# A change to a kernel

A Trainium2 kernel in raw Bass. Each change is traced through the code before it is run; then its result is given, and at the end why.

## The inputs

From the reference program:

~~~python
kernel_name = 'mk_prb_d2_jaxref_r4_7cb4f4'
~~~

The reference program's inputs, by name, type and shape:

~~~text
L0_attn_input_sequence: float32 [2, 2048, 256]
L0_attn_steps_raw: float32 [64]
L0_attn_G_raw: float32 [64]
L0_attn_A_raw: float32 [64]
L0_attn_B_mat: float32 [64, 256, 2]
L0_attn_C_mat: float32 [256, 64, 2]
L0_attn_D_vec: float32 [256]
L0_ffn_weights: float32 [256, 256]
L0_ffn_scale: float32 [256]
L0_ffn_bias: float32 [256]
L1_attn_W_qkv: float32 [256, 768]
L1_attn_b_qkv: float32 [768]
L1_attn_W_out: float32 [256, 256]
L1_attn_b_out: float32 [256]
L1_ffn_ln1_w: float32 [256]
L1_ffn_ln2_w: float32 [256]
L1_ffn_wqkv: float32 [384, 256]
L1_ffn_wo: float32 [256, 256]
L1_ffn_gate_w: float32 [8, 256]
L1_ffn_w13: float32 [8, 1024, 256]
L1_ffn_w2: float32 [8, 256, 512]
~~~

## The kernel

This version passes the check below. Parts that the changes do not touch are left out, as marked.

~~~python
from contextlib import ExitStack
import concourse.bass as bass
from concourse import mybir
ALU = mybir.AluOpType
ACT = mybir.ActivationFunctionType
AX = mybir.AxisListType
F32 = mybir.dt.float32
F32R = mybir.dt.float32r
BF16 = mybir.dt.bfloat16
ds = bass.ds
P = 128
B, L, D = 2, 2048, 256
# ... lines 13 to 15 left out
BT = TPB * P
# ... lines 17 to 24 left out
HEADS, HD = 16, 16
GH = 4
NG = HEADS // GH
NGB = B * NG
KV = 4
VW = 32
PAIRS = GH // 2
PROD_Q = (0, 0, 1)
PROD_K = (0, 1, 0)
NPROD = len(PROD_Q)
HALF = P // 2
DOTS = NPROD * HD
SLOPED = 4
NAUG = (2 * SLOPED + 2) * HEADS * L // P
MASKED = -1e30
NE, FFN = 8, 512
FT = FFN // P
SCALE = HD ** -0.5
class Chain:
    def __init__(self, eng, sem):
        self.eng, self.sem, self.start, self.n = eng, sem, 0, 0
# ... lines 46 to 48 left out
    def settle(self):
        self.eng.wait_ge(self.sem, self.start + self.n)
# ... lines 51 to 56 left out
def front(nc, A, M):
    with ExitStack() as ctx:
        def sb(name, shape, dt=F32):
            return ctx.enter_context(nc.sbuf_tensor(name, shape, dt))
        def sem(name):
            return nc.alloc_semaphore(name)
# ... lines 63 to 84 left out
        AHEAD = 2 * KD
# ... lines 86 to 88 left out
        def _(sp):
# ... lines 90 to 93 left out
            with sp.Fori(0, NBLK // 2) as ip:
                for s in range(2):
                    sp.wait_ge(s_xfree, ip * 2 + (s + 1))
                    sp.dma_start(x_in[s][:, :, :], x_d[:, ds((ip * 2 + s) * TPB, TPB), :]).then_inc(s_x[s], 16)
# ... lines 98 to 104 left out
        def _(act):
# ... lines 106 to 111 left out
            with act.Fori(0, NBLK // 2) as ip:
                for s in range(2):
# ... lines 114 to 116 left out
                    for k in range(KD):
                        act.wait_ge(s_tr, blk * KD + (AHEAD + k + 1))
                        nc.scalar.activation(xnT[:, k, ds(blk * BT, BT)], tr[k][:, :], ACT.Copy).then_inc(s_xnT, 1)
# ... lines 120 to 125 left out
        def _(pe):
            pe.sem_inc(s_tr, AHEAD)
# ... lines 128 to 144 left out
        def _(dve):
# ... lines 146 to 199 left out
            with dve.Fori(0, NBLK // 2) as ip:
                ch.enter(ip, 2 * (2 * TPB + 1))
                for s in range(2):
# ... lines 203 to 215 left out
                    dve.wait_ge(s_tr, blk * KD + (AHEAD - KD))
# ... lines 217 to 227 left out
        M[name] = ctx.enter_context(nc.sbuf_tensor("m_" + name, shape, F32))
    M["s_mid_weights"] = nc.alloc_semaphore("mid_weights_loaded")
def recurrence(nc, A, M):
    f1, f2, pw, r1, r2 = M["f1"], M["f2"], M["pw"], M["r1"], M["r2"]
    with ExitStack() as ctx:
        def sb(name, shape, dt=F32):
            return ctx.enter_context(nc.sbuf_tensor(name, shape, dt))
# ... lines 235 to 251 left out
        def _(sp):
            sp.dma_start(aug[:, :], A["c_aug"]).then_inc(s_aug, 16)
            for dst, src in ((M["c_mat"][:, :], A["c_mat"]),
# ... lines 255 to 263 left out
                with nc.allow_non_contiguous_dma(reason="a vector, one feature per partition"):
                    sp.dma_start(dst, src).then_inc(M["s_mid_weights"], 16)
            sp.dma_start(M["bv"][:, :], A["b_qkv"][2 * D:3 * D].partition_broadcast(P)).then_inc(M["s_mid_weights"], 16)
            sp.wait_ge(s_augr, 1)
            sp.dma_start(M["aug_d"].rearrange("r h t -> (r h t)").rearrange("(p n) -> p n", p=P),
# ... lines 269 to 271 left out
        def _(dve):
# ... lines 273 to 275 left out
            with dve.Fori(0, CHUNK - 1) as i:
                ch.enter(i, 4)
                p1, p2 = f1v[:, :, ds(i, 1)], f2v[:, :, ds(i, 1)]
                n1, n2 = f1v[:, :, ds(i + 1, 1)], f2v[:, :, ds(i + 1, 1)]
# ... lines 280 to 306 left out
            with dve.Fori(0, CHUNK // 4) as i4:
                ch.enter(i4, 8)
                for o in range(4):
                    yi = y[:, :, 1:, ds(i4 * 4 + o, 1)].rearrange("p b c o -> p b (c o)")
                    ch.did(v.scalar_tensor_tensor(yi, g1[:, :, 0:NCH - 1], r1[:, ds(i4 * 4 + o, 1)], yi,
                                                  ALU.mult, ALU.add))
                ch.settle()
                for o in range(4):
                    yi = y[:, :, 1:, ds(i4 * 4 + o, 1)].rearrange("p b c o -> p b (c o)")
                    ch.did(v.scalar_tensor_tensor(yi, g2[:, :, 0:NCH - 1], r2[:, ds(i4 * 4 + o, 1)], yi,
                                                  ALU.mult, ALU.add))
            ch.leave(CHUNK // 4)
def middle(nc, A, M):
    with ExitStack() as ctx:
        def sb(name, shape, dt=F32):
            return ctx.enter_context(nc.sbuf_tensor(name, shape, dt))
        def sem(name):
            return nc.alloc_semaphore(name)
# ... lines 325 to 345 left out
        va = sb("m_va", [P, TPB, HEADS, VW])
        vb = sb("m_vb", [P, TPB, KV, VW])
        NS = 7
        xf = [sb(f"m_xf{i}", [P, BT]) for i in range(2)]
        rots = [sb(f"m_rot{i}", [P, BT]) for i in range(2)]
        part = [sb(f"m_part{m}", [P, 2, BT], F32R) for m in range(NS)]
# ... lines 352 to 354 left out
        s_c, s_f, s_fs = sem("mid_cy_ready"), sem("mid_ffn_ready"), sem("mid_ffn_scaled")
# ... lines 356 to 371 left out
        va_d = M["va_d"].rearrange("(n p) c -> p n c", p=P)
        vb_d = M["vb_d"].rearrange("(n p) c -> p n c", p=P)
# ... lines 374 to 376 left out
        def run(eng, alone, both):
            alone()
            with eng.Fori(0, NBLK // 2 - 1) as ip:
# ... lines 380 to 387 left out
        def _(pool):
# ... lines 389 to 391 left out
            nc.gpsimd.memset(va[:, :, :, HD:HD + 1], 1.0)
            nc.gpsimd.memset(vb[:, :, :, HD:HD + 1], 1.0).then_inc(s_zero, 1)
            with pool.Fori(0, NBLK // 2) as ip:
                for s in range(2):
                    blk = ip * 2 + s
                    pool.wait_ge(s_x1, blk + 1)
                    pool.dma_start(x_in[s][:, :, :], x_d[:, ds(blk * TPB, TPB), :]).then_inc(s_x[s], 16)
        @block.sync
        def _(sp):
            for free in (*s_pst, *s_st, s_vst):
                sp.sem_inc(free, 16)
            with sp.Fori(0, NBLK // 2) as ip:
                b = ip // 2
                for s in range(2):
# ... lines 406 to 408 left out
                    sp.dma_start(x1_d[:, ds(blk * TPB, TPB), :], x1[s][:, :, :]).then_inc(s_st[s], 16)
                    sp.dma_start(xn_d[:, ds(blk * TPB, TPB), :], xn2[s][:, :, :]).then_inc(s_st[s], 16)
                    for m in range(NS):
                        if m == 4:
                            sp.wait_ge(s_va, blk * 2 + 1)
                            sp.dma_start(va_d[:, ds(blk * TPB, TPB), :],
# ... lines 415 to 419 left out
                        else:
                            dram, row, n = M["kb_d"], b * (KV * HD), KV * HD
                        sp.dma_start(dram[:, ds(row, n), ds(tok, BT)].rearrange("a f t -> f a t"),
                                     part[m][0:n, :, :].bitcast(F32)).then_inc(s_pst[m], 16)
                    sp.wait_ge(s_va, blk * 2 + 2)
                    sp.dma_start(vb_d[:, ds(blk * TPB, TPB), :],
# ... lines 426 to 432 left out
        def _(pe):
            def first_products(ip, s):
                blk = ip * 2 + s
                for k in range(KD):
                    pe.matmul(ps[k][:, :], c_mat[:, k * P:(k + 1) * P], y[:, ds(blk * BT, BT)],
                              start=True, stop=True).then_inc(s_c, 1)
                for k in range(KD):
                    for c in range(KD):
                        ins = pe.matmul(ps[2 + k][:, :], w_sgn[:, c, k * P:(k + 1) * P],
                                        xnT[:, c, ds(blk * BT, BT)], start=(c == 0), stop=(c == KD - 1))
# ... lines 443 to 466 left out
            def features(n, w, at, m, src):
                for c in range(KD):
                    ins = pe.matmul(ps[BANK[n % 4]][0:m, :], w[:, c, at:at + m], src[:, c, :],
                                    start=(c == 0), stop=(c == KD - 1))
                ins.then_inc(s_pr, 1)
            def values(n, w, at, m, src, tiles):
                for i, j in enumerate(tiles):
                    for c in range(KD):
                        ins = pe.matmul(ps[BANK[n % 4]][:, i * m:(i + 1) * m], src[:, c, j * P:(j + 1) * P],
                                        w[:, c, at:at + m], start=(c == 0), stop=(c == KD - 1))
# ... lines 477 to 485 left out
            def both(ip, s, more, ahead):
# ... lines 487 to 498 left out
                values(4, wa, 2 * D, D, xT, (0, 1))
                pe.wait_ge(s_lo, blk * NS + 2)
                values(5, wa, 2 * D, D, xT, (2, 3))
# ... lines 502 to 514 left out
                features(10, wb, 2 * D, KV * HD, hT)
                features(11, wb, 2 * D + KV * HD, KV * HD, hT)
# ... lines 517 to 521 left out
                values(12, wb, 2 * D + 2 * KV * HD, KV * HD, hT, range(TPB))
# ... lines 523 to 525 left out
        def _(act):
# ... lines 527 to 558 left out
            def both(ip, s, more, ahead):
                blk = ip * 2 + s
                def high(m):
                    n = P if m < 6 else KV * HD
# ... lines 563 to 567 left out
                    if m < 4:
                        sc.activation(part[m][:, 0, :], ps[BANK[m]][:, :], ACT.Identity,
                                      bias=ba[:, m:m + 1]).then_inc(s_hi, 1)
                    else:
                        sc.activation(part[m][0:n, 0, :], xf[(s * NS + m) % 2][0:n, :], ACT.Copy).then_inc(s_hi, 1)
# ... lines 573 to 590 left out
        def _(dve):
# ... lines 592 to 597 left out
            ch.did(v.tensor_scalar(w_sgn[:, :, :], w_raw[:, :, :], 0.0, 2.0, ALU.is_ge, ALU.mult))
# ... lines 599 to 601 left out
            def form_u(ip, s):
                blk = ip * 2 + s
                for k in range(KD):
                    dve.wait_ge(s_fs, blk * KD + (k + 1))
                    ch.did(v.tensor_scalar(fs[:, k, :], f[:, k, :], -CLIP, CLIP, ALU.max, ALU.min))
                    dve.wait_ge(s_c, blk * KD + (k + 1))
                    ch.did(v.scalar_tensor_tensor(u[:, k, :], xnT[:, k, ds(blk * BT, BT)], cols[:, k, 0:1],
# ... lines 609 to 651 left out
            def both(ip, s, more, ahead):
                blk, b = ip * 2 + s, ip // 2
                tok = (ip % 2) * (2 * BT) + s * BT
                def low(m):
                    n = P if m < 6 else KV * HD
                    high = part[m][0:n, 0, :].bitcast(F32)
                    dve.wait_ge(s_hi, blk * NS + (m + 1))
                    if m < 4:
                        ins = v.scalar_tensor_tensor(part[m][:, 1, :], ps[BANK[m]][:, :], ba[:, m:m + 1], high,
                                                     ALU.add, ALU.subtract)
                    else:
                        ins = v.tensor_tensor(part[m][0:n, 1, :], xf[(s * NS + m) % 2][0:n, :], high, ALU.subtract)
                    ins.then_inc(s_lo, 1)
                def rope(m):
                    rot = rots[m % 2]
                    i = (s * NS + m) % 2
                    n = P if m < 6 else KV * HD
# ... lines 669 to 671 left out
                    ch.did(v.tensor_tensor(xf[i][0:n, :], ps[BANK[a % 4]][0:n, :], cos[0:n, ds(tok, BT)], ALU.mult))
                    v.tensor_tensor(rot[0:n, :], ps[BANK[r % 4]][0:n, :], sin[0:n, ds(tok, BT)],
# ... lines 674 to 687 left out
                for q in range(2):
                    dve.wait_ge(s_pr, blk * 13 + (5 + q))
                    for i in range(2):
                        ins = v.tensor_tensor(
                            va[:, 2 * q + i, :, 0:HD],
                            ps[BANK[q]][:, i * D:(i + 1) * D].rearrange("p (h c) -> p h c", c=HD),
                            bv[:, :].rearrange("p (h c) -> p h c", c=HD), ALU.add)
# ... lines 695 to 708 left out
                v.tensor_copy(vb[:, :, :, 0:HD].rearrange("p j h c -> p (j h) c"),
                              ps[BANK[0]][:, 0:TPB * KV * HD].rearrange("p (n c) -> p n c", c=HD)).then_inc(s_pd, 1)
# ... lines 711 to 718 left out
            both(NBLK // 2 - 1, 0, True, False)
            both(NBLK // 2 - 1, 1, False, False)
STEPS = 2 * NGB
QB = 512
NQB = L // QB
KT = L // P
WIDE = 512
RING = 7
# ... lines 727 to 733 stand in the diff
def columns(qb, kt):
    return max(0, kt * P - qb * QB)
# ... lines 736 to 741 stand in the diff
    pe = dve = act = 0.0
    ring, out = [], []
    reduced, opened, exped, copied = {}, {}, {}, {}
    m = s = v = n = r = 0
    def free(k):
        return max([ring[len(ring) + j - RING] for j in range(k) if len(ring) + j >= RING] + [0.0]) + after_free
    def rows_ready():
        at = r // NQB * NMX + LAST_MAX[r % NQB]
        return reduced[at] + 1.4 if at in reduced else 1e9
    for step in range(-1, 3):
        work = []
        cap = {"max": (step + 1) * NMX + LEAD, "score": (step + 1) * NSP, "value": (step + 1) * NGR,
               "turn": (step + 1) * NQB, "rows": (step + 1) * NQB + AHEAD}
        while True:
# ... lines 756 to 758 left out
            if s < cap["score"] and s - PAIRS * v < NPB // 2:
                can["score"] = max(free(2), opened.get(s // NSP * NQB + SCORES[s % NSP][0], 1e9))
            if v < cap["value"] and PAIRS * (v + 1) <= s:
                qb, kt, _ = SCORES[PAIRS * (v % NGR)]
                block = v // NGR * NQB + qb
                can["value"] = max(exped[PAIRS * v + 1],
                                   copied.get(block - 1, 1e9) if kt == 0 and block else 0.0) + after_free
# ... lines 766 to 772 left out
            first = min(can.values())
            fill = sorted((dve if k == "max" else act, k) for k in ("max", "score")
# ... lines 775 to 777 left out
            elif fill:
                what = fill[0][1]
            else:
                what = min(can, key=can.get)
            at = can[what]
            late = load if at > pe + 0.03 else 0.0
            if what == "max":
                work.append((what, m - step * NMX))
                qb, p, qt, k0, w = MAXES[m % NMX]
                pe = at + late + max(0.2, w / 2400 + issue) + (mask if k0 + w == (qt + 1) * P else 0)
                for j in range(2):
                    dve = max(dve, pe + drain) + 0.04 + w / 960
                    ring.append(dve)
                reduced[m] = dve
                m += 1
            elif what == "score":
# ... lines 794 to 804 stand in the diff
                qb, kt, _ = SCORES[PAIRS * (v % NGR)]
                pe = at + 0.14 + 4 * (QB - columns(qb, kt)) / 2400
                if kt == 4 * qb + 3:
                    act = max(act, pe + drain + 0.1) + 0.53
                    copied[v // NGR * NQB + qb] = act
                v += 1
            elif what == "turn":
                work.append((what, n - step * NQB))
                pe = at + 0.45
# ... lines 814 to 816 left out
            else:
                work.append((what, r - step * NQB))
                pe = at + 0.3
# ... lines 820 to 824 left out
    first = [(what, k - (NMX if what == "max" else NQB)) for what, k in out[0]]
    last = [(what, k) for what, k in out[2] if not (what == "max" and k >= NMX or what == "rows" and k >= NQB)]
    return first, out[2], last
def slot_table(work):
    at, held = {}, []
    for what, n in work:
        if what in ("max", "score"):
            at[what, n] = len(held)
            held += [(what, 2 * n), (what, 2 * n + 1)]
        elif what in ("turn", "rows"):
            at[what, n] = len(held)
            held.append((what, n))
    return at, held
def attention(nc, A, M):
    with ExitStack() as ctx:
        def sb(name, shape, dt=F32):
            return ctx.enter_context(nc.sbuf_tensor(name, shape, dt))
        def sem(name):
            return nc.alloc_semaphore(name)
        ps, ident = M["ps"], M["ident"]
# ... lines 845 to 854 stand in the diff
        mrow = [sb(f"a_mrow{i}", [2 * 2 * PAIRS, QB], F32R) for i in range(2)]
        o_sb = [sb(f"a_o{i}", [P, QB]) for i in range(2)]
        rec = sb("a_rec", [P, 4, GH])
        o_row = [sb(f"a_orow{i}", [P, 4, GH * HD]) for i in range(2)]
        zeros = sb("a_zeros", [P, 4, D])
        ps_o = ps[RING]
        s_c, s_zs = sem("att_consts_loaded"), sem("att_zeros_stored")
        s_q = [sem(f"att_operands_loaded{i}") for i in range(5)]
        s_v = [sem(f"att_values_loaded{i}") for i in range(5)]
        s_mt = sem("att_max_pair_scored")
        s_md = sem("att_max_tile_reduced")
        s_top = sem("att_row_maxima")
        s_hi = sem("att_max_high_part")
        s_mp = sem("att_max_parts_ready")
        s_rt = sem("att_max_rows_turned")
        s_re = sem("att_max_rows_copied")
# ... lines 871 to 876 stand in the diff
        s_te = sem("att_turned_taken")
        s_os = [sem(f"att_rows_stored{i}") for i in range(2)]
        s_dve = sem("att_dve")
        BEFORE, WORK, LAST = orders()
        HELD = slot_table(WORK)[1]
        HELD += [("pad", 0)] * (-len(HELD) % RING)
        NSC = 2 * NSP
        EX0, PV0, OE0, TT0, TE0, RT0, RE0, MP0, TOP0, MD0 = 16, NPB // GH, 1, 2, NQB, 1, NQB, 1, NQB, 512
        NL = 2 * (2 * NPROD + 2) * 16
        NMR = 2 * 16
        ZEROED = NTILES // 4 * 16
        va_d = M["va_d"].rearrange("(k p) c -> p k c", p=P)
        vb_d = M["vb_d"].rearrange("(k p) c -> p k c", p=P)
        def slot_sem(t):
            return t if t < 2 else 2 + (t - 2) % 3
        def filled(t):
            return 1 if t < 2 else (t - 2) // 3 + 1
        def work_of(t):
# ... lines 895 to 937 stand in the diff
            def rows(t, n):
                qb, r = n % NQB, t + n // NQB
                sp.wait_ge(s_re, t * NQB + (n + 1 + RE0))
                for j in range(2):
                    at = HALF * j + max_row(r)
                    sp.dma_start(q_op[r % 3][at:at + 2, :, qb * QB:(qb + 1) * QB].bitcast(F32),
# ... lines 944 to 954 stand in the diff
                tb = t - NGB if t >= NGB else t
                b, g = tb // NG, tb % NG
                ao = M["ao_d"][t // NGB].rearrange("(k p) c -> p k c", p=P)
                for what, n in work_of(t):
                    if what == "rows":
                        rows(t, n)
                    elif what == "turn":
                        sp.wait_ge(s_te, t * NQB + (n + 1 + TE0))
                        sp.dma_start(ao[:, ds(b * KT + n * 4, 4), ds(g * (GH * HD), GH * HD)],
                                     o_row[n % 2][:, :, :]).then_inc(s_os[n % 2], 16)
            for t in range(STEPS):
                step(t)
            for o in range(2):
                sp.wait_ge(s_os[o], STEPS * NQB // 2 * 16 + 16)
        @block.gpsimd
        def _(pool):
# ... lines 971 to 978 left out
            def parts(t, n):
                high, low = (mpart[:, :, c, :].rearrange("p j (h k) -> p j h k", h=PAIRS) for c in range(2))
                top = row_top[:, :, :].rearrange("p (j h) k -> p j h k", j=2)
                pool.wait_ge(s_top, t * NQB + (n + 1 + TOP0))
                pool.wait_ge(s_rt, t * NQB + (n + RT0))
                nothing = zeros[:, 0, 0:4 * GH].rearrange("p (j h k) -> p j h k", j=2, h=PAIRS)
                nc.gpsimd.tensor_tensor(high, top, nothing, ALU.add).then_inc(s_hi, 1)
                pool.wait_ge(s_hi, t * NQB + (n + 1))
                nc.gpsimd.tensor_tensor(low, top, high.bitcast(F32), ALU.subtract).then_inc(s_mp, 1)
            for n in range(AHEAD):
                parts(0, n)
            def step(t):
# ... lines 991 to 999 stand in the diff
        def _(pe):
# ... lines 1001 to 1007 stand in the diff
                        half = slice(HALF * j, HALF * (j + 1))
                        ins = pe.matmul(outs[j][:, HALF * n:HALF * (n + 1)], steps[n][half, :], fill[half, :],
                                        start=False, stop=(n == 1))
                return ins
            def max_pair(r, n, outs):
                qb, p, qt, k0, w = MAXES[n % NMX]
                o, kp = r % 3, (0 if r >= NGB else p)
                diagonal = k0 + w == (qt + 1) * P
                for j in range(2):
                    part = slice(HALF * j, HALF * j + max_row(r))
                    ins = pe.matmul(outs[j][:, 0:w], q_op[o][part, p, qt * P:(qt + 1) * P],
                                    k_op[o][part, kp, k0:k0 + w], start=True, stop=not diagonal)
                if diagonal:
                    ins = mask([out[:, w - P:w] for out in outs], before_q)
                ins.then_inc(s_mt, 1)
            def score_pair(r, n, outs):
# ... lines 1024 to 1036 stand in the diff
                of_tile = mpart[:, :, :, :].bitcast(F32).rearrange("p j c (h k) -> p (j c h) k", h=PAIRS)
                for k in range(4):
                    ins = pe.transpose(ps[bank][0:2 * GH, k * P:(k + 1) * P], of_tile[:, :, k], ident[:, :])
                ins.then_inc(s_rt, 1)
            def free_slots(t, held, first, count):
                last = {}
                for u in range(first - RING, first - RING + count):
                    past = u < 0
# ... lines 1045 to 1048 left out
                    back = {"max": 2 * NMX, "score": NSC, "turn": NQB, "rows": NQB}[what] if past else 0
# ... lines 1050 to 1052 left out
                if "turn" in last:
                    pe.wait_ge(s_te, t * NQB + (last["turn"] + TE0))
                if "rows" in last:
                    pe.wait_ge(s_re, t * NQB + (last["rows"] + RE0))
                if "score" in last:
                    pe.wait_ge(s_ex, t * NSC + (last["score"] + EX0))
# ... lines 1059 to 1074 left out
            pe.wait_ge(s_re, AHEAD + RE0)
            def step(t):
# ... lines 1077 to 1079 left out
                for what, n in work:
                    if what != "value":
                        u = slot_of[what, n]
                        outs = [ps[(u + j) % RING] for j in range(2)]
                    if what == "max":
# ... lines 1085 to 1087 left out
                        max_pair(t + n // NMX, n, outs)
                    elif what == "rows":
                        free_slots(t, held, u, 1)
                        turn_rows(t, n, u % RING)
                    elif what == "score":
                        qb, kt, p = SCORES[n]
                        if kt == 0 and p == 0:
                            pe.wait_ge(s_mr[qb], (t + 1) * NMR)
                        free_slots(t, held, u, 2)
                        score_pair(t, n, outs)
                    elif what == "value":
                        qb, kt, _ = SCORES[n * PAIRS]
                        c0 = columns(qb, kt)
                        if n == 0:
# ... lines 1102 to 1112 stand in the diff
                        free_slots(t, held, u, 1)
                        pe.wait_ge(s_oe, t * NQB + (n + 1 + OE0))
                        for j in range(4):
                            ins = pe.transpose(outs[0][:, j * P:(j + 1) * P],
                                               o_sb[n % 2][:, j * P:(j + 1) * P], ident[:, :])
                        ins.then_inc(s_tt, 1)
            for t in range(STEPS):
                step(t)
        @block.scalar
        def _(act):
            act.sem_inc(s_ex, EX0)
            act.sem_inc(s_oe, OE0)
            act.sem_inc(s_re, RE0)
            def rows(t, n, bank):
                if n >= 2:
                    act.wait_ge(s_mr[(n - 2) % NQB], (t + ((n - 2) // NQB + 1)) * NMR)
                act.wait_ge(s_rt, t * NQB + (n + 1 + RT0))
                nc.scalar.activation(mrow[n % 2][:, :], ps[bank][0:2 * GH, :], ACT.Copy).then_inc(s_re, 1)
# ... lines 1131 to 1134 left out
            def step(t):
                work = work_of(t)
                slot_of = slot_table(work)[0]
                for what, n in work:
                    if what == "score":
                        qb, kt, p = SCORES[n]
                        c0 = columns(qb, kt)
                        if p == 0:
# ... lines 1143 to 1149 stand in the diff
                        rows(t, n, slot_of[what, n] % RING)
                    elif what == "value":
                        qb, kt, _ = SCORES[n * PAIRS]
                        if kt == 4 * qb + 3:
                            act.wait_ge(s_tt, t * NQB + (qb - 2 + 1 + TT0))
                            act.wait_ge(s_pv, t * NGR + (n + 1 + PV0))
                            nc.scalar.activation(o_sb[qb % 2][:, :], ps_o[:, :], ACT.Copy).then_inc(s_oe, 1)
            for t in range(STEPS):
                step(t)
        @block.vector
        def _(dve):
# ... lines 1161 to 1165 left out
            def max_pair(t, n, banks):
                qb, p, qt, k0, w = MAXES[n % NMX]
                if n % NMX == 0 or MAXES[n % NMX - 1][0] != qb:
                    dve.wait_ge(s_top, t * NQB + (n // NMX * NQB + qb - NQB + 1 + TOP0))
# ... lines 1170 to 1173 left out
                if n % NMX == LAST_MAX[qb]:
                    block = n // NMX * NQB + qb
                    dve.wait_ge(s_mp, t * NQB + (block + MP0))
# ... lines 1177 to 1184 left out
            def step(t):
                work = work_of(t)
                slot_of = slot_table(work)[0]
                for what, n in work:
                    if what == "max":
                        max_pair(t, n, [(slot_of[what, n] + j) % RING for j in range(2)])
                    elif what == "turn":
                        turned = ps[slot_of[what, n] % RING].rearrange("p (j h c) -> p j h c", j=4, h=GH)
                        dve.wait_ge(s_te, t * NQB + (n + TE0))
                        dve.wait_ge(s_tt, t * NQB + (n + 1 + TT0))
                        ch.did(v.reciprocal(rec[:, :, :], turned[:, :, :, HD]))
                        ch.settle()
                        dve.wait_ge(s_os[n % 2], t * (NQB // 2 * 16) + (n // 2 * 16 + 16))
                        v.tensor_tensor(o_row[n % 2][:, :, :].rearrange("p j (h c) -> p j h c", h=GH),
                                        turned[:, :, :, 0:HD],
                                        rec[:, :, :].unsqueeze(3).to_broadcast([P, 4, GH, HD]), ALU.mult
                                        ).then_inc(s_te, 1)
            for t in range(STEPS):
                step(t)
def after(nc, A, M):
    with ExitStack() as ctx:
        def sb(name, shape, dt=F32):
            return ctx.enter_context(nc.sbuf_tensor(name, shape, dt))
        def sem(name):
            return nc.alloc_semaphore(name)
# ... lines 1210 to 1239 left out
        def _(sp):
            for dst, src in ((w[0][:, :, :], A["w_out"].rearrange("(k p) m -> p k m", p=P)),
# ... lines 1242 to 1245 left out
                sp.dma_start(dst, src).then_inc(s_w, 16)
            with sp.Fori(0, NBLK // 2) as ip:
                for s in range(2):
                    blk = ip * 2 + s
                    sp.wait_ge(s_xp, blk + 1)
                    for tile, d in zip((ao[0][s], ao[1][s], x1[s], xn[s]), rows):
                        sp.dma_start(tile[:, :, :], d[:, ds(blk * TPB, TPB), :]).then_inc(s_in[s], 16)
            sp.dma_start(M["w13"][:, :, :], A["w13"].rearrange("e (k p) m -> p (e k) m", p=P)).then_inc(M["s_w13"], 16)
        @block.gpsimd
        def _(pool):
            nc.gpsimd.memset(lgT[:, :], 0.0).then_inc(s_z, 1)
            pool.sem_inc(s_hk, 1)
            with pool.Fori(0, NBLK) as blk:
                pool.wait_ge(s_h, blk + 1)
                nc.gpsimd.tensor_copy(h2r[:, ds(blk * TPB, TPB), :], h2[:, :, :]).then_inc(s_hk, 1)
        def run(eng, first, both, last):
            first(0, 0)
            with eng.Fori(0, NBLK // 2 - 1) as ip:
# ... lines 1264 to 1345 left out
        def _(dve):
# ... lines 1347 to 1350 left out
            def residual(ip, s):
# ... lines 1352 to 1367 left out
                v.tensor_tensor(res[:, ds(blk * TPB, TPB), :], r[:, :, :], xp[:, :, :], ALU.add).then_inc(s_xp, 1)
# ... lines 1369 to 1380 left out
            def back(ip, s):
                blk = ip * 2 + s
                dve.wait_ge(s_lx, blk + 1)
                v.tensor_copy(lg[:, ds(blk * TPB, TPB), :],
# ... lines 1385 to 1400 left out
NTILES = TOK * 2 // TR + NE
PER = TOK // TR
def route(nc, A, M):
    with ExitStack() as ctx:
        def sb(name, shape, dt=F32):
            return ctx.enter_context(nc.sbuf_tensor(name, shape, dt))
        def sem(name):
            return nc.alloc_semaphore(name)
# ... lines 1409 to 1421 left out
        tot, base, full, need, end, count = (sb(f"r_{n}", [P, NE]) for n in
                                             ("tot", "base", "full", "need", "end", "count"))
        more = sb("r_more", [P, NE, PER])
        at = sb("r_at", [P, NTILES, NE])
# ... lines 1426 to 1428 left out
        s_arg, s_ex = sem("route_exp_argument"), sem("route_exp")
        s_tot, s_cnt = sem("route_totals_ready"), sem("route_counts_ready")
        s_pos, s_sc = sem("route_places_ready"), sem("route_rows_scattered")
# ... lines 1432 to 1434 left out
        def _(sp):
            for dst, src in ((rank[:, :], "c_rank"), (steps[:, :, :], "c_steps"), (tiles[:, :], "c_tiles"),
                             (upper[:, :], "c_upper")):
                sp.dma_start(dst, A[src]).then_inc(s_w, 16)
            sp.dma_start(M["w2"][:, :, :], A["w2"].rearrange("e (k p) m -> p (e k) m", p=P)).then_inc(M["s_w2"], 16)
        @block.scalar
        def _(act):
            act.wait_ge(s_arg, 1)
            nc.scalar.activation(ex[:, :, :], ex[:, :, :], ACT.Exp).then_inc(s_ex, 1)
# ... lines 1444 to 1451 left out
        def _(pool):
            nc.gpsimd.memset(ones[:, :], 1.0).then_inc(s_one, 1)
            pool.wait_ge(s_pos, 1)
            for n in range(NT):
                for c in range(2):
                    pool.indirect_dma_start(
                        out=M["hs_d"], out_offset=bass.IndirectOffsetOnAxis(ap=pos[c][:, n:n + 1], axis=0),
                        in_=h2r[:, n, :], in_offset=None).then_inc(s_sc, 16)
            pool.wait_ge(s_sc, NT * 2 * 16)
        @block.vector
        def _(dve):
# ... lines 1463 to 1472 left out
            dve.wait_ge(s_ex, 1)
# ... lines 1474 to 1503 left out
            step(v.scalar_tensor_tensor(base[:, :], full[:, :], float(TR), ps[0][:, 0:NE], ALU.mult, ALU.add))
            step(v.tensor_scalar(base[:, :], base[:, :], -1.0, None, ALU.add))
            step(v.tensor_tensor(base[:, 1:], base[:, 1:], cum[:, 0:NE - 1, NT - 1], ALU.subtract))
            step(v.tensor_tensor(cum[:, :, :], cum[:, :, :], base[:, :].unsqueeze(2).to_broadcast([P, NE, NT]),
# ... lines 1508 to 1513 left out
            step(v.tensor_tensor(at[:, :, :], tiles[:, :].unsqueeze(2).to_broadcast([P, NTILES, NE]),
                                 end[:, :].unsqueeze(1).to_broadcast([P, NTILES, NE]), ALU.is_ge))
            step(v.tensor_reduce(et[:, :], at[:, :, :], AX.X, ALU.add))
            step(v.tensor_scalar(et[:, :], et[:, :], float(NE - 1), None, ALU.min))
            step(v.tensor_copy(M["tile_expert"][:, :], et[:, :]))
def experts(nc, A, M, out):
    with ExitStack() as ctx:
        def sb(name, shape, dt=F32):
            return ctx.enter_context(nc.sbuf_tensor(name, shape, dt))
        def sem(name):
            return nc.alloc_semaphore(name)
# ... lines 1525 to 1539 left out
        AHEAD = 2
# ... lines 1541 to 1544 left out
        def _(sp):
            for s in range(2):
                sp.sem_inc(s_st[s], 16)
            def load(n, s):
                sp.wait_ge(s_ht, n + 1)
                sp.dma_start(x_in[s][:, :], hs_d[:, ds(n, 1), :].rearrange("p o d -> p (o d)")).then_inc(s_x[s], 16)
            def store(n, s):
                sp.wait_ge(s_y, n + (1 + AHEAD))
                sp.dma_start(ys_d[:, ds(n, 1), :].rearrange("p o d -> p (o d)"), y[s][:, :]).then_inc(s_st[s], 16)
            for n in range(4):
                load(n, n % 2)
            with sp.Fori(0, NTILES // 2 - 2) as i:
                for s in range(2):
                    load(i * 2 + (s + 4), s)
# ... lines 1559 to 1564 left out
        def _(pe):
            pe.sem_inc(s_ht, AHEAD)
            pe.sem_inc(s_gt, AHEAD)
            pe.sem_inc(s_dn, AHEAD)
            pe.wait_ge(M["s_w13"], 16)
            pe.wait_ge(M["s_w2"], 16)
            def expert(n):
                return pe.value_load(M["tile_expert"][0:1, ds(n, 1)], min_val=0, max_val=NE - 1)
            def turn_rows(i, n, s):
                pe.wait_ge(s_x[s], i * 16 + 16)
                pe.wait_ge(s_hT, n + AHEAD)
# ... lines 1576 to 1579 left out
            def up(n, s):
                e = expert(n)
                pe.wait_ge(s_hT, n + (1 + AHEAD))
                pe.wait_ge(s_g, n + 1)
                for part, bank in enumerate((ps_g[s], ps_u[s])):
                    for k in range(KD):
                        ins = pe.matmul(bank[:, :], hT[s][:, k, :],
                                        w13[:, ds(e * KD + k, 1), part * FFN:(part + 1) * FFN].rearrange(
                                            "p o m -> p (o m)"), start=(k == 0), stop=(k == KD - 1))
                ins.then_inc(s_up, 1)
            def turn_products(n, s):
                pe.wait_ge(s_g, n + (1 + AHEAD))
                pe.wait_ge(s_gT, n + AHEAD)
# ... lines 1593 to 1595 left out
            def down(n, s):
                e = expert(n)
                pe.wait_ge(s_gT, n + (1 + AHEAD))
                pe.wait_ge(s_y, n + AHEAD)
                for f in range(FT):
                    ins = pe.matmul(ps_y[:, 0:D], gT[s][:, f, :],
                                    w2[:, ds(e * FT + f, 1), :].rearrange("p o m -> p (o m)"),
# ... lines 1603 to 1629 left out
        def _(act):
            act.sem_inc(s_hT, AHEAD)
            act.sem_inc(s_gT, AHEAD)
            def rows(n, s):
                act.wait_ge(s_ht, n + (1 + AHEAD))
# ... lines 1635 to 1637 left out
            def silu(n, s):
                act.wait_ge(s_up, n + (1 + AHEAD))
                act.wait_ge(s_g, n + 1)
                nc.scalar.activation(si[s][:, :], ps_g[s][:, :], ACT.Silu).then_inc(s_si, 1)
            def products(n, s):
                act.wait_ge(s_gt, n + (1 + AHEAD))
# ... lines 1644 to 1660 left out
        def _(dve):
            v = nc.vector
            dve.sem_inc(s_up, AHEAD)
            dve.sem_inc(s_g, AHEAD)
            dve.sem_inc(s_y, AHEAD)
# ... lines 1666 to 1669 left out
            def result(i, n, s):
                dve.wait_ge(s_dn, n + (1 + AHEAD))
# ... lines 1672 to 1684 left out
        def sem(name):
            return nc.alloc_semaphore(name)
# ... lines 1687 to 1721 left out
def program(nc, A, out):
    with ExitStack() as ctx:
        def dram(name, shape, dt=F32):
            return nc.dram_tensor(name, shape, dt).ap()
        M = {"x1_d": dram("x1_rows", (TOK, D)), "xn_d": dram("xn_rows", (TOK, D)),
             "qa_d": dram("qa_parts", (2, B * D, L), F32), "ka_d": dram("ka_parts", (2, B * D, L), F32),
             "qb_d": dram("qb_parts", (2, B * D, L), F32), "kb_d": dram("kb_parts", (2, B * KV * HD, L), F32),
             "aug_d": dram("aug_rows", (2 * SLOPED + 2, HEADS, L), F32),
             "va_d": dram("va_tiles", (TOK, HEADS * VW)), "vb_d": dram("vb_tiles", (TOK, KV * VW)),
# ... lines 1731 to 1736 left out
            def sb(name, shape, dt=F32):
                return first.enter_context(nc.sbuf_tensor(name, shape, dt))
# ... lines 1739 to 1764 left out
def constants():
    import numpy as np
    bf = np.dtype("bfloat16")
    c = {"c_ident": np.eye(P, dtype=np.float32)}
    c["c_rank"] = np.tile(np.arange(NE, 0, -1, dtype=np.float32), (P, 1))
    c["c_steps"] = np.tile(np.arange(PER, dtype=np.float32) * TR, (P, NE, 1))
    c["c_tiles"] = np.tile(np.arange(NTILES, dtype=np.float32), (P, 1))
    c["c_upper"] = np.triu(np.ones((P, P), np.float32), 1)
    r, k = np.arange(P)[:, None] % HALF, np.arange(P)[None, :]
# ... lines 1774 to 1780 stand in the diff
    sign = np.where(np.arange(HD) < HD // 2, -1.0, 1.0).astype(np.float32)[:, None]
    c["c_cos"] = np.tile(np.cos(emb), (P // HD, 1)).astype(np.float32)
    c["c_sin"] = np.tile(np.sin(emb) * sign, (P // HD, 1)).astype(np.float32)
    slope = np.array([2.0 ** -0.5 * (2.0 ** -0.5) ** i for i in range(HEADS)], np.float32) / np.float32(SCALE)
    s1 = np.ldexp(np.round(np.ldexp(np.frexp(slope)[0], 12)), np.frexp(slope)[1] - 12).astype(np.float32)
    s2 = slope - s1
    pos = np.arange(L, dtype=np.float32)[None, :]
    one = np.ones((HEADS, 1), np.float32)
    ups = [s1[:, None] + 0 * pos, one * pos, s2[:, None] + 0 * pos, one * pos]
    downs = [one * pos, -s1[:, None] + 0 * pos, one * pos, -s2[:, None] + 0 * pos]
    rows = np.stack([*ups, *downs, 0 * pos - one, 0 * pos - one])
    at = np.arange(HEADS).reshape(NG, PAIRS, 2).transpose(0, 2, 1).reshape(-1)
    c["c_aug"] = np.ascontiguousarray(rows[:, at, :].reshape(P, NAUG).astype(np.float32))
    return c
def kernel(**inputs):
# ... lines 1796 to 1801 left out
    nq, nk = HEADS * HD, KV * HD
    swap = _np.arange(nq + nk) // HD * HD + (_np.arange(nq + nk) % HD + HD // 2) % HD
# ... lines 1804 to 1826 left out
~~~

## The check

Each version is built for the chip and then run in the instruction-level simulator with its race detector on. The run must end, and the outputs must be finite and agree with the reference within bounds. A version can fail by a data race, a semaphore race, a deadlock, NaN or inf, wrong values, a read of memory that it has not written, or a refusal by the build. The simulator fills memory that was never written with NaN and refuses most reads of bytes that still belong to an earlier tile.

## Change 1, to the kernel above

~~~diff
--- before.py
+++ after.py
@@ -727,7 +727,8 @@
 NPB = 16
 LEAD = 52
 def score_pairs():
-    return [(qb, kt, p) for qb in range(NQB) for kt in range(4 * (qb + 1)) for p in range(PAIRS)]
+    return [(qb, kt, p) for qb in range(NQB) for d in range(4)
+            for kt in (*range(d * qb, (d + 1) * qb), 4 * qb + d) for p in range(PAIRS)]
 def max_pairs():
     return [(qb, p, qt, k0, min(WIDE, (qt + 1) * P - k0)) for qb in range(NQB) for p in range(PAIRS)
             for qt in range(4 * qb, 4 * (qb + 1)) for k0 in range(0, (qt + 1) * P, WIDE)]
@@ -736,6 +737,7 @@
 SCORES, MAXES = score_pairs(), max_pairs()
 NSP, NMX = len(SCORES), len(MAXES)
 NGR = NSP // PAIRS
+DIAGONAL = [n for n in range(NSP) if SCORES[n][1] >= 4 * SCORES[n][0]]
 LAST_MAX = [max(m for m in range(NMX) if MAXES[m][0] == qb) for qb in range(NQB)]
 AHEAD = sum(m < LEAD for m in LAST_MAX)
 def orders(look=0.1, after_free=0.10, drain=0.13, load=0.17, issue=0.055, mask=0.12):
@@ -794,11 +796,11 @@
                 work.append((what, s - step * NSP))
                 qb, kt, _ = SCORES[s % NSP]
                 w = QB - columns(qb, kt)
-                pe = at + late + max(0.2, w / 2400 + issue) + (mask if kt >= 4 * qb else 0)
+                pe = at + late + max(0.2, w / 2400 + issue)
                 for j in range(2):
                     act = max(act, pe + drain) + 0.146 + w / 1400
                     ring.append(act)
-                exped[s] = act
+                exped[s] = act + (0.6 if kt >= 4 * qb else 0)
                 s += 1
             elif what == "value":
                 work.append((what, v - step * NGR))
@@ -845,10 +847,9 @@
         q_op = [sb(f"a_q{i}", [P, PAIRS, L], F32R) for i in range(3)]
         k_op = [sb(f"a_k{i}", [P, PAIRS, L], F32R) for i in range(3)]
         v_op = [sb(f"a_v{i}", [P, KT, GH * VW]) for i in range(3)]
-        prob = [sb(f"a_p{i}", [P, QB]) for i in range(NPB)]
+        prob = sb("a_p", [P, NPB, QB])
         fill = sb("a_fill", [P, HALF], BF16)
         before_q = [sb(f"a_before{n}", [P, P], BF16) for n in range(2)]
-        after_q = [sb(f"a_after{n}", [P, P], BF16) for n in range(2)]
         mx = sb("a_mx", [P, 2, PAIRS, KT, L // WIDE])
         row_top = sb("a_rowtop", [P, 2 * PAIRS, 4])
         mpart = sb("a_mpart", [P, 2, 2, PAIRS * 4], F32R)
@@ -871,6 +872,7 @@
         s_mr = [sem(f"att_max_rows_stored{i}") for i in range(NQB)]
         s_sc = sem("att_pair_scored")
         s_ex = sem("att_exp_done")
+        s_cut = sem("att_exp_masked")
         s_pv = sem("att_value_product")
         s_oe = sem("att_out_copied")
         s_tt = sem("att_turned")
@@ -895,43 +897,47 @@
             return LAST if t == STEPS - 1 else WORK
         def max_row(r):
             return DOTS if r >= NGB else DOTS + SLOPED
-        def load(eng, t):
+        LOADS = [("dots", j, n) for j in range(2) for n in range(NPROD)] + [("extra", j, 0) for j in range(2)] + [
+            ("values", 0, 0)]
+        LOAD_EVERY = NSP // len(LOADS)
+        def load(eng, t, piece):
             o, second = t % 3, t >= NGB
             q_sem, v_sem = s_q[slot_sem(t)], s_v[slot_sem(t)]
             tb = t - NGB if second else t
             b = tb // NG
             g = tb % NG
             q_d, k_d = (M["qb_d"], M["kb_d"]) if second else (M["qa_d"], M["ka_d"])
-            for j in range(2):
-                for n in range(NPROD):
-                    at = HALF * j + n * HD
-                    eng.dma_start(q_op[o][at:at + HD, :, :].bitcast(F32),
-                                 q_d[PROD_Q[n], ds(tb * (GH * HD), GH * HD), :].rearrange(
-                                     "(p j d) t -> j d p t", p=PAIRS, j=2)[j]).then_inc(q_sem, 16)
-                    if second:
-                        eng.dma_start(k_op[o][at:at + HD, 0, :].bitcast(F32),
-                                     k_d[PROD_K[n], ds(tb * HD, HD), :]).then_inc(q_sem, 16)
-                    else:
-                        eng.dma_start(k_op[o][at:at + HD, :, :].bitcast(F32),
-                                     k_d[PROD_K[n], ds(tb * (GH * HD), GH * HD), :].rearrange(
-                                         "(p j d) t -> j d p t", p=PAIRS, j=2)[j]).then_inc(q_sem, 16)
+            what, j, n = piece
+            if what == "dots":
+                at = HALF * j + n * HD
+                eng.dma_start(q_op[o][at:at + HD, :, :].bitcast(F32),
+                              q_d[PROD_Q[n], ds(tb * (GH * HD), GH * HD), :].rearrange(
+                                  "(p j d) t -> j d p t", p=PAIRS, j=2)[j]).then_inc(q_sem, 16)
+                if second:
+                    eng.dma_start(k_op[o][at:at + HD, 0, :].bitcast(F32),
+                                  k_d[PROD_K[n], ds(tb * HD, HD), :]).then_inc(q_sem, 16)
+                else:
+                    eng.dma_start(k_op[o][at:at + HD, :, :].bitcast(F32),
+                                  k_d[PROD_K[n], ds(tb * (GH * HD), GH * HD), :].rearrange(
+                                      "(p j d) t -> j d p t", p=PAIRS, j=2)[j]).then_inc(q_sem, 16)
+            elif what == "extra":
                 at = HALF * j + DOTS
                 if second:
                     for c in range(2):
                         eng.dma_start(k_op[o][at + c:at + c + 1, 0, :].bitcast(F32),
-                                     M["aug_d"][2 * SLOPED + c:2 * SLOPED + c + 1, 0, :]).then_inc(q_sem, 16)
+                                      M["aug_d"][2 * SLOPED + c:2 * SLOPED + c + 1, 0, :]).then_inc(q_sem, 16)
                 else:
                     heads = ds(g * GH + j * PAIRS, PAIRS)
                     eng.dma_start(q_op[o][at:at + SLOPED, :, :].bitcast(F32),
-                                 M["aug_d"][0:SLOPED, heads, :]).then_inc(q_sem, 16)
+                                  M["aug_d"][0:SLOPED, heads, :]).then_inc(q_sem, 16)
                     eng.dma_start(k_op[o][at:at + SLOPED + 2, :, :].bitcast(F32),
-                                 M["aug_d"][SLOPED:2 * SLOPED + 2, heads, :]).then_inc(q_sem, 16)
-            if second:
+                                  M["aug_d"][SLOPED:2 * SLOPED + 2, heads, :]).then_inc(q_sem, 16)
+            elif second:
                 eng.dma_start(v_op[o][:, :, 0:VW],
-                             vb_d[:, ds(b * KT, KT), ds(g * VW, VW)]).then_inc(v_sem, 16)
+                              vb_d[:, ds(b * KT, KT), ds(g * VW, VW)]).then_inc(v_sem, 16)
             else:
                 eng.dma_start(v_op[o][:, :, :],
-                             va_d[:, ds(b * KT, KT), ds(g * GH * VW, GH * VW)]).then_inc(v_sem, 16)
+                              va_d[:, ds(b * KT, KT), ds(g * GH * VW, GH * VW)]).then_inc(v_sem, 16)
         block = ctx.enter_context(nc.Block())
         @block.sync
         def _(sp):
@@ -944,11 +950,11 @@
                                  mrow[n % 2][4 * j:4 * (j + 1), :].bitcast(F32)).then_inc(s_mr[qb], 16)
             for o in range(2):
                 sp.sem_inc(s_os[o], 16)
-            for dst, src in ((fill, "c_fill"), (before_q[0], "c_before0"), (before_q[1], "c_before1"),
-                             (after_q[0], "c_after0"), (after_q[1], "c_after1")):
+            for dst, src in ((fill, "c_fill"), (before_q[0], "c_before0"), (before_q[1], "c_before1")):
                 sp.dma_start(dst[:, :], A[src]).then_inc(s_c, 16)
-            load(sp, 0)
-            load(sp, 1)
+            for t in range(2):
+                for piece in LOADS:
+                    load(sp, t, piece)
             for n in range(AHEAD):
                 rows(0, n)
             def step(t):
@@ -991,9 +997,18 @@
                 for what, n in work_of(t):
                     if what == "rows":
                         parts(t, n)
-                        if n == AHEAD and t + 2 < STEPS:
+                    elif what == "score":
+                        qb, kt, p = SCORES[n]
+                        if n % LOAD_EVERY == 1 and n // LOAD_EVERY < len(LOADS) and t + 2 < STEPS:
                             pool.wait_ge(s_pv, t * NGR + PV0)
-                            load(pool, t + 2)
+                            pool.wait_ge(s_sc, t * NSP + n)
+                            load(pool, t + 2, LOADS[n // LOAD_EVERY])
+                        if kt >= 4 * qb:
+                            at, c0 = 2 * n % NPB, columns(qb, kt)
+                            tile = prob[:, at:at + 2, c0:c0 + P]
+                            pool.wait_ge(s_ex, t * NSC + (2 * n + 2 + EX0))
+                            nc.gpsimd.affine_select(tile, tile, [[0, 2], [1, P]], ALU.is_ge, 0.0, base=0,
+                                                    channel_multiplier=-1).then_inc(s_cut, 1)
             for t in range(STEPS):
                 step(t)
         @block.tensor
@@ -1001,7 +1016,7 @@
             pe.sem_inc(s_tt, TT0)
             pe.sem_inc(s_rt, RT0)
             pe.sem_inc(s_pv, PV0)
-            pe.wait_ge(s_c, 80)
+            pe.wait_ge(s_c, 48)
             def mask(outs, steps):
                 for n in range(2):
                     for j in range(2):
@@ -1024,13 +1039,10 @@
                 qb, kt, p = SCORES[n]
                 o, kp = r % 3, (0 if r >= NGB else p)
                 c0 = columns(qb, kt)
-                diagonal = kt >= 4 * qb
                 for j in range(2):
                     part = slice(HALF * j, HALF * j + max_row(r) + 2)
                     ins = pe.matmul(outs[j][:, c0:QB], k_op[o][part, kp, kt * P:(kt + 1) * P],
-                                    q_op[o][part, p, qb * QB + c0:(qb + 1) * QB], start=True, stop=not diagonal)
-                if diagonal:
-                    ins = mask([out[:, c0:c0 + P] for out in outs], after_q)
+                                    q_op[o][part, p, qb * QB + c0:(qb + 1) * QB], start=True, stop=True)
                 ins.then_inc(s_sc, 1)
             def turn_rows(t, n, bank):
                 pe.wait_ge(s_mp, t * NQB + (n + 1 + MP0))
@@ -1102,11 +1114,14 @@
                             pe.wait_ge(s_v[slot_sem(t)], filled(t) * 16)
                         if kt == 0:
                             pe.wait_ge(s_oe, t * NQB + (qb + OE0))
-                        pe.wait_ge(s_ex, t * NSC + (n * GH + GH + EX0))
+                        if kt >= 4 * qb:
+                            pe.wait_ge(s_cut, t * len(DIAGONAL) + DIAGONAL.index(n * PAIRS + 1) + 1)
+                        else:
+                            pe.wait_ge(s_ex, t * NSC + (n * GH + GH + EX0))
                         for h in range(GH):
                             hk = 0 if t >= NGB else h
                             ins = pe.matmul(ps_o[VW * h:VW * h + VW, c0:QB], v_op[o][:, kt, hk * VW:hk * VW + VW],
-                                            prob[(n * GH + h) % NPB][:, c0:QB], start=(kt == 0),
+                                            prob[:, (n * GH + h) % NPB, c0:QB], start=(kt == 0),
                                             stop=(kt == 4 * qb + 3))
                         ins.then_inc(s_pv, 1)
                     else:
@@ -1143,7 +1158,7 @@
                             act.wait_ge(s_pv, t * NGR + (n // PAIRS + 1))
                         act.wait_ge(s_sc, t * NSP + (n + 1))
                         for j in range(2):
-                            nc.scalar.activation(prob[(2 * n + j) % NPB][:, c0:QB],
+                            nc.scalar.activation(prob[:, (2 * n + j) % NPB, c0:QB],
                                                  ps[(slot_of[what, n] + j) % RING][:, c0:QB],
                                                  ACT.Exp, scale=SCALE).then_inc(s_ex, 1)
                     elif what == "rows":
@@ -1774,7 +1789,6 @@
     c["c_fill"] = np.where(r == np.arange(HALF)[None, :], MASKED, 0.0).astype(np.float32).astype(bf)
     for n in range(2):
         c[f"c_before{n}"] = np.where(k < HALF * n + r, 1.0, 0.0).astype(np.float32).astype(bf)
-        c[f"c_after{n}"] = np.where(k > HALF * n + r, 1.0, 0.0).astype(np.float32).astype(bf)
     inv = (1.0 / 10000.0 ** (np.arange(0, HD, 2, dtype=np.float32) / np.float32(HD))).astype(np.float32)
     ang = (np.arange(L, dtype=np.float32)[:, None] * inv[None, :]).astype(np.float32)
     emb = np.concatenate([ang, ang], axis=1).T
~~~

### Trace

1. The hunks in order.
   - `score_pairs` reorders the key tiles of each `qb`: for `d` in 0..3, tiles `d*qb..(d+1)*qb-1`, then diagonal `4*qb+d`.
   - `DIAGONAL` lists the score indices whose tile is diagonal.
   - `orders` drops the mask time on scores and adds 0.6 to `exped`.
   - `prob` becomes one tensor `[P, NPB, QB]`; `after_q` goes.
   - `s_cut` is new.
   - `load` is cut into 9 pieces (`LOADS`), `LOAD_EVERY = NSP // 9`.
   - sync loads three constants, then every piece for t = 0 and 1.
   - Pool issues load pieces at score steps and runs `affine_select` on diagonal tiles.
   - PE waits `s_c` 48, `score_pair` loses its mask, and the value product waits on `s_cut` for diagonals.
   - The activation writes `prob[:, slot, c0:QB]`; the `c_after` constants go.

2. Order of tiles. L=2048, QB=512, so NQB=4. For qb=0 the ranges are empty: tiles 0,1,2,3, all diagonal. For qb=1: 0,4,1,5,2,6,3,7. For qb=2: 0,1,8,2,3,9,4,5,10,6,7,11. For qb=3: 0,1,2,12,3,4,5,13,...,9,10,11,15. Every tile 0..4qb+3 occurs once; the first is kt=0 and the last is 4qb+3. So `start=(kt == 0)`, `stop=(kt == 4 * qb + 3)`, and the ACT test `kt == 4 * qb + 3` still fall on the first and last. NSP = 2*(4+8+12+16) = 80, NGR = 40, NSC = 160.

3. Does accumulation hold when a narrow diagonal precedes wider tiles? The first tile kt=0 has c0 = max(0, -qb*512) = 0, so it writes all 512 columns with `start`. The Trainium skill says a matmul without `first_mm` adds where the bit is set. Tile 4 of qb=1 has c0=0, tile 5 has c0=128; each adds onto its own columns and later full tiles add onto all. The sum is order-independent.

   The four heads of `ps_o` use partitions 32h..32h+31, separate quadrants, each with its own `start`. No change there.

4. `DIAGONAL` counts. Per qb, 4 tiles times 2 pairs: 32 entries per step. For the value n, `DIAGONAL.index(n * PAIRS + 1) + 1`: for n=0, index(1)=1, wait 2; for n=3, index 7, wait 8. The pair p=1 of a diagonal tile is always the entry after p=0, so the wait covers both. For t=1, value 0 waits 32+2. `s_cut` starts at 0 and only Pool increments it, once per select.

   Does Pool follow increasing n? It walks `work_of(t)`, where scores appear as s increases, so yes. A step's list holds scores 0..79 exactly, as `cap["score"]` is (step+1)*NSP; the loop end is not printed, but `EX0` offsets per step in the passing kernel rest on the same fact.

5. Completion: does count 2 imply both selects done? The Trainium skill says a Pool instruction's completion needs all eight cores, and increments fire on it. In-order increments by one engine reach 2 only after both. Each select works on its own tile.

6. The Pool wait `s_ex >= t*NSC + 2n+2+EX0`. ACT increments once per activation, `EX0` = 16 at start. After score n of step t, the count is 16 + 160t + 2n+2. Exact. ACT writes slots 2n and 2n+1 mod 16; Pool takes `at = 2 * n % NPB`, slots at, at+1, at most 14,15. In range.

   Next: can ACT overwrite the slot before Pool has cut it? Slot reuse for score n is at n+8; ACT waits, at p==0, `s_pv >= t*NGR + n//PAIRS + 1` under a left-out condition line. `PV0 = 16//4 = 4`, so this means values up to n//2-4 are complete, and that diagonal value waited on `s_cut`. So Pool's write precedes the PE read, which precedes ACT's write.

7. Non-diagonal values wait for the exps only on `s_ex`: n*4+4+16 counts all four exps. No Pool instruction touches those slots before the read. An earlier select of the same slot was ordered by step 6.

   The diagonal value no longer waits `s_ex` directly. ACT wrote columns c0..511, Pool only c0..c0+127. PE reads c0:QB, so columns beyond c0+128 come from ACT through ACT → `s_ex` → Pool → `s_cut` → PE. The chain is transitive: Pool waited on the full count before its select.

8. Semantics of the cut. Prob's partition is the key k, column is query. Tile `prob[:, at:at+2, c0:c0+P]` is `[P, 2, 128]`, pattern `[[0,2],[1,P]]`, base 0, multiplier -1: value = q - k, kept when >= 0, else 0.0. The old mask put -1e30 where `k > HALF*n + r`. There `steps[n]` is the stationary operand with its contraction index r as partition and its free index as output partition (key): key > query column HALF*n+r. Same set. c0 = kt*128 - qb*512 is where key kt*128 begins. Match.

   Masked entries previously gave exp(-huge)=0; now exp of an unmasked score and then 0.

9. Could that unmasked exp overflow to inf? The row maximum subtracted through the two extra rows covers causal keys only (`MAXES` keeps `before_q`). For a masked key, score minus max could be positive: the ALiBi term for heads is slope*(key-query)-like, with `ups` s1*q-row and `downs`. For t<NGB, slope up to 0.707, and the key can lie up to 127 ahead. Signs: q_op holds `ups` (s1, pos, s2, pos), k_op holds `downs` (pos, -s1, pos, -s2): s1*kpos - s1*qpos. So a future key gains slope*(k-q), after SCALE up to 0.707*127 = 90 for the steepest head. exp(88.7) overflows fp32.

   The max itself is at least the diagonal's dot (bias 0). So the exponent is about 89.8 plus dot difference at k-q=127; at 126, 89.1. Overflow is likely for head 0 at the corner, giving inf in `prob`.

   Is inf harmful? The select replaces it with 0.0 rather than multiplying, so PE never reads it. If the check watches values "on the way", inf in `prob` could be flagged. The listed failure is in outputs finite; whether an intermediate inf from an activation halts the run, the printed lines do not settle.

10. Operand legality: Pool select reads and writes SBUF float32, no PSUM. A 3-D pattern, in place. Pool to Pool ordering: neighbouring selects take distinct slots, and a slot comes round again only behind the chain of step 6, which Pool joins by its `s_ex` wait; the Trainium skill warns about other-core partitions, and the select keeps each partition.

11. Loads. LOADS = 6+2+1 = 9; LOAD_EVERY = 8. Pieces go at n = 1, 9, ..., 65, with index 0..8. Waits: `s_pv >= t*40+4` means all values of step t-1 complete, so v_op[(t+2)%3] and the scores of t-1 are free. `s_sc >= t*80+n` is pacing. But max pairs: step t-1's maxes on q_op[(t-1)%3] ran before step t's, being LEAD ahead; all precede. The `q_op` rows DOTS.. for maxima: `rows` for t+2 come only in step t+1 or as lead-in of step t+1.

    Who reads t+2's operand first? `max_pair(t + n // NMX)` reaches r=t+1 within step t, thus t+2 in step t+1, behind `s_q` waits in left-out lines. All pieces issue by n=65 of step t, with no dependence on step t+1.

12. Deadlock: Pool in order now waits for `s_ex` amid `parts` for rows. PE's rows turn waits `s_mp`; Pool's wait for score n precedes a later rows entry in the same list order as PE and ACT follow. Each wait refers to earlier list entries. The value at v=0 of the next step: `s_pv >= t*40+4` at n=1 needs step t-1's values only, and these precede in order. Totals of DMA counts: second has 12+4=16 loads, first 12+4=16, matching `NL` = 2*8*16 = 256.

    Piece 0 sits at n=1 before the select for n=1; no cycle.

13. `s_c` 48 = three DMAs of 16. Does the zeros store also use it? It has `s_zs`. Space shrinks by two small tiles.

14. Weighing: synchronisation and masking close. The riskiest item is the unmasked exp, whose inf is replaced by a select before PE reads it; the line that closes the value path is `pe.wait_ge(s_cut, ...)`. Whether an intermediate inf is tolerated remains the open point, and the arithmetic of step 9 says an inf in the steepest head is probable, so the forecast is for an inf on the way.

Verdict before the run: it produces NaN or inf (chance of passing: 42 in 100).

### Result

The version produced NaN or inf.

~~~text
NonfiniteError: dt.float32@banks_set:[[4096, 128], [1, 512]]_acted has 24 nonfinite elements, 0.03662109375%
~~~

## Trying a fix

Step 9 found this: `dt.float32@banks_set` with `[1, 512]` and `_acted` fits the `ACT.Exp` result on a full-width PSUM tile, and 24 nonfinite elements fit its corner. Every exponent of a row needs one common downward shift, which the ones column divides out again.

~~~diff
--- before.py
+++ after.py
@@ -850,4 +850,5 @@
         prob = sb("a_p", [P, NPB, QB])
         fill = sb("a_fill", [P, HALF], BF16)
+        shift = sb("a_shift", [P, 1])
         before_q = [sb(f"a_before{n}", [P, P], BF16) for n in range(2)]
         mx = sb("a_mx", [P, 2, PAIRS, KT, L // WIDE])
@@ -992,4 +993,5 @@
                 pool.wait_ge(s_hi, t * NQB + (n + 1))
                 nc.gpsimd.tensor_tensor(low, top, high.bitcast(F32), ALU.subtract).then_inc(s_mp, 1)
+            nc.gpsimd.memset(shift[:, :], -40.0).then_inc(s_cut, 1)
             for n in range(AHEAD):
                 parts(0, n)
@@ -1116,5 +1118,5 @@
                             pe.wait_ge(s_oe, t * NQB + (qb + OE0))
                         if kt >= 4 * qb:
-                            pe.wait_ge(s_cut, t * len(DIAGONAL) + DIAGONAL.index(n * PAIRS + 1) + 1)
+                            pe.wait_ge(s_cut, t * len(DIAGONAL) + DIAGONAL.index(n * PAIRS + 1) + 2)
                         else:
                             pe.wait_ge(s_ex, t * NSC + (n * GH + GH + EX0))
@@ -1139,4 +1141,5 @@
             act.sem_inc(s_oe, OE0)
             act.sem_inc(s_re, RE0)
+            act.wait_ge(s_cut, 1)
             def rows(t, n, bank):
                 if n >= 2:
@@ -1161,5 +1164,5 @@
                             nc.scalar.activation(prob[:, (2 * n + j) % NPB, c0:QB],
                                                  ps[(slot_of[what, n] + j) % RING][:, c0:QB],
-                                                 ACT.Exp, scale=SCALE).then_inc(s_ex, 1)
+                                                 ACT.Exp, bias=shift[:, 0:1], scale=SCALE).then_inc(s_ex, 1)
                     elif what == "rows":
                         rows(t, n, slot_of[what, n] % RING)
~~~

A bias of -40 brings the steepest head's 89.8 to 49.8 and leaves about 39 for dot differences below 88.7. A row's maximum becomes about 4e-18, well inside fp32, and the reciprocal removes the factor. The memset takes the first count of `s_cut`, so each product wait rises by one. Larger dot differences, or a race or deadlock hidden behind the inf, remain possible; the overflow itself should be gone. Chance of passing: 80 in 100.

The patched version passed the check.

The run confirms that the check passes with the shift while the select, the `s_cut` chain and the split loads stay. It cures the overflow for these inputs; the bound on dot differences is untested, as is a chip. A score whose exponent is more than about 47 below its row's maximum now gives a weight below the smallest normal fp32 number. "needs one common downward shift" is too strong: a mask before `ACT.Exp` also serves. "each product wait rises by one": only diagonal ones do.

## Why change 1 failed

The rule comes from the message: a nonfinite activation result stops the run, even if it is overwritten later. Before the change, `mask(..., after_q)` added about -1e30 to future keys ahead of `ACT.Exp`, so no masked exponent could overflow.

On a chip (not run) the inf is likely harmless: the `s_cut` wait puts the replacement by 0.0 before PE reads.

The trace in hindsight. The forecast was right, and step 9 decided it. Step 6 puts ACT's `s_pv` wait under a left-out condition line, but `if p == 0:` is printed and the wait is the line right under it, shown in the diff; the step's conclusion stands. Step 11 is wrong that the `rows` entries for t+2 come only in step t+1: `AHEAD` is 3, so by the caps in `orders` three of the four come in step t+1 and one in step t+2. None comes earlier, so that conclusion stands too. The order-independence in step 3 holds up to fp32 rounding.

Recounted: 80 scores, 40 groups, 32 diagonals, `LOAD_EVERY` 8, pieces at 1 to 65, 256 for `NL`. The failing run settles the doubt left open in steps 9 and 14.

Steps 4, 11 and 12 lean partly on left-out lines (loop end, `s_q` waits). The trace named no second fault. The patched version keeps the tile order, the single `prob` tensor, the split loads, the select and the `s_cut` chain, with its counts raised by one, and passes, which supports those parts of the trace without testing any of them alone.

To carry over. When a causal mask moves from before an exponential to after it, bound the exponent at the masked positions, including position-bias terms, against a maximum taken over unmasked keys only. Here the check also rejects an inf that is later replaced. A shift common to a whole softmax row buys headroom, but only as much as its size.
